# A change to a kernel

A Trainium2 kernel in Tile. Each change is traced through the code before it is run; then its result is given, and at the end why.

## The inputs

From the reference program:

~~~python
kernel_name = 'mk_xattn_ffn_d1_seqx_r4_a1f975'
~~~

The reference program's inputs, by name, type and shape:

~~~text
x: float32 [4, 512, 512]
ctx_1024: float32 [4, 512, 256]
L0_xattn_Wq: float32 [512, 512]
L0_xattn_bq: float32 [512]
L0_xattn_Wk: float32 [256, 512]
L0_xattn_bk: float32 [512]
L0_xattn_Wv: float32 [256, 512]
L0_xattn_bv: float32 [512]
L0_xattn_Wkv_dca: float32 [256, 1024]
L0_xattn_bkv_dca: float32 [1024]
L0_xattn_qn_w: float32 [32]
L0_xattn_qn_b: float32 [32]
L0_xattn_kn_w: float32 [32]
L0_xattn_kn_b: float32 [32]
L0_xattn_kn_dca_w: float32 [32]
L0_xattn_kn_dca_b: float32 [32]
L0_xattn_Wo: float32 [512, 512]
L0_xattn_bo: float32 [512]
L0_ffn_gate_w: float32 [64, 512]
L0_ffn_w_gate: float32 [64, 352, 512]
L0_ffn_w_up: float32 [64, 352, 512]
L0_ffn_w_down: float32 [64, 512, 352]
L0_ffn_sh_gate: float32 [704, 512]
L0_ffn_sh_up: float32 [704, 512]
L0_ffn_sh_down: float32 [512, 704]
~~~

## The kernel

This version passes the check below. Parts that the changes do not touch are left out, as marked.

~~~python
from contextlib import ExitStack
import concourse.bass as bass
import concourse.tile as tile
from concourse import mybir
from concourse.masks import make_identity, make_upper_triangular
from concourse._compat import with_exitstack
F32 = mybir.dt.float32
I32 = mybir.dt.int32
U32 = mybir.dt.uint32
AF = mybir.ActivationFunctionType
ALU = mybir.AluOpType
AX = mybir.AxisListType
P = 128
B, S, D = 4, 512, 512
SC, KD = 512, 256
DCA = 16
SM = SC - DCA
H, HD = 16, 32
NT = B * S // P
TB = S // P
NC = D // P
E, F, TOPK = 64, 352, 6
CAP = 2 * ((B * S * TOPK + E - 1) // E)
CT = CAP // P
NCOL = E * CT
Q = 32
NSLOT = E * CAP
FS = 704
FC = [(0, 128), (128, 128), (256, 96)]
FSC = [(i * P, min(P, FS - i * P)) for i in range((FS + P - 1) // P)]
SCALE = HD ** -0.5
LN_EPS, QK_EPS = 1e-5, 1e-6
WIDTHS = (160, 192, 224, 256, CAP)
HALF = P // 2
BEFORE = 2
FAR = float(1 << 20)
@with_exitstack
def xattn_moe_kernel(ctx, tc, a, out):
    nc = tc.nc
    const = ctx.enter_context(tc.tile_pool(name="const", bufs=1))
    keep = ctx.enter_context(tc.tile_pool(name="keep", bufs=1))
    dram = ctx.enter_context(tc.tile_pool(name="dram", bufs=1, space=bass.MemoryType.DRAM))
    h2_d = dram.tile([B * S, D], F32, name="h2_d")
    h2T_d = dram.tile([D, B * S], F32, name="h2T_d")
    list_d = [dram.tile([NSLOT, 1], I32, name=f"list_d{k}") for k in range(TOPK)]
    eo_d = dram.tile([NSLOT, D], F32, name="eo_d")
    acc = keep.tile([P, NT, D], F32, name="acc")
    ident = const.tile([P, P], F32, name="ident")
    make_identity(nc, ident)
    before = const.tile([P, P], F32, name="before")
    mhalf = const.tile([P, H], F32, name="mhalf")
    nc.gpsimd.memset(mhalf, -0.5)
    less_mean = const.tile([P, P], F32, name="less_mean")
    nc.gpsimd.memset(less_mean, 0.0)
    for r in range(NC):
        nc.gpsimd.memset(less_mean[r * HD:(r + 1) * HD, r * HD:(r + 1) * HD], -1.0 / HD)
    nc.gpsimd.tensor_tensor(less_mean, less_mean, ident, ALU.add)
    ones = const.tile([P, P], F32, name="ones")
    nc.gpsimd.memset(ones, 1.0)
    make_upper_triangular(nc, before, val=1.0, diag=False)
    expert_id = const.tile([P, E], F32, name="expert_id")
    nc.gpsimd.iota(expert_id, pattern=[[1, E]], base=0, channel_multiplier=0,
                   allow_small_or_imprecise_dtypes=True)
    token_id = const.tile([P, NT], I32, name="token_id")
    nc.gpsimd.iota(token_id, pattern=[[P, NT]], base=1, channel_multiplier=1)
    zero_i = const.tile([P, NCOL], I32, name="zero_i")
    nc.gpsimd.memset(zero_i, 0)
    slot_get = keep.tile([P, NT, TOPK], I32, name="slot_get")
    top_w = keep.tile([P, NT, TOPK], F32, name="top_w")
    taken = keep.tile([P, E], F32, name="taken")
    nc.gpsimd.memset(taken, 0.0)
    def layernorm_of(pool, src, tag):
        st = pool.tile([P, 6], F32, tag=tag + "_st", name=tag + "_st")
        nc.vector.bn_stats(st, src)
        mv = pool.tile([P, 2], F32, tag=tag + "_mv", name=tag + "_mv")
        nc.vector.bn_aggr(mv, st)
        ve = pool.tile([P, 1], F32, tag=tag + "_ve", name=tag + "_ve")
        nc.vector.tensor_scalar(ve, mv[:, 1:2], LN_EPS, None, ALU.add)
        r = pool.tile([P, 1], F32, tag=tag + "_r", name=tag + "_r")
        nc.gpsimd.tensor_tensor(r, ve, mhalf[:, :1], ALU.pow)
        return mv[:, 0:1], r
    slabs = ctx.enter_context(tc.tile_pool(name="slabs", bufs=8))
    def slab(*shape):
        n = 1
        for m in shape:
            n *= m
        names = "abc"[:len(shape)]
        return slabs.tile([P, NC * D], F32, tag="slab", name="slab")[:, :n].rearrange(
            f"p ({' '.join(names)}) -> p {' '.join(names)}", **dict(zip(names, shape)))
    sh_gu, sh_down = [], []
    def load_shared():
        for c in range(NC):
            sh_gu.append(slab(2 * FS))
            nc.sync.dma_start(sh_gu[-1], a["sh_guT"][c * P:(c + 1) * P, :])
        for f in range(0, len(FSC), 3):
            sh_down.append(slab(3, D))
            full = min(3, FS // P - f)
            nc.sync.dma_start(sh_down[-1][:, :full, :],
                              a["sh_downT"][f * P:(f + full) * P, :].rearrange("(c p) n -> p c n", p=P))
            if full < 3:
                nc.sync.dma_start(sh_down[-1][:FS % P, full, :], a["sh_downT"][(f + full) * P:, :])
    def shared(b, get):
        xT = slab(NC, S)
        nc.sync.dma_start(xT, h2T_d.rearrange("(c p) n -> p c n", p=P)[:, :, b * S:(b + 1) * S])
        yield
        hid = [get.hid() for _ in range(0, len(FSC), 3)]
        def product(dst, w0):
            for c in range(NC):
                nc.tensor.matmul(dst, sh_gu[c][:, w0:w0 + P], xT[:, c, :], start=c == 0, stop=c == NC - 1)
        for fc, (f0, fn) in enumerate(FSC):
            pg, pu = get.pair()
            product(pg, f0)
            if fn == P:
                product(pu, FS + FS % P + f0)
            else:
                pu = pg[fn:]
            yield
            sg = get.sg()
            nc.scalar.activation(sg[:fn], pg[:fn], AF.Silu)
            nc.vector.tensor_tensor(hid[fc // 3][:fn, fc % 3, :], sg[:fn], pu[:fn], ALU.mult)
            yield
        for m in range(TB):
            pd = get.pd()
            for fc, (f0, fn) in enumerate(FSC):
                nc.tensor.matmul(pd, hid[fc // 3][:fn, fc % 3, m * P:(m + 1) * P], sh_down[fc // 3][:fn, fc % 3, :],
                                 start=fc == 0, stop=fc == len(FSC) - 1)
            t = b * TB + m
            nc.vector.tensor_tensor(acc[:, t, :], pd, acc[:, t, :], ALU.add)
            yield
    swp = ctx.enter_context(tc.tile_pool(name="swp", bufs=1))
    lists = swp.tile([P, 2 * NCOL], I32, name="lists")
    kind_i = swp.tile([P, E], I32, name="kind_i")
    with ExitStack() as att:
        wts = att.enter_context(tc.tile_pool(name="wts", bufs=1))
        w2 = att.enter_context(tc.tile_pool(name="w2", bufs=2))
        small = att.enter_context(tc.tile_pool(name="small", bufs=4))
        ps_s = att.enter_context(tc.tile_pool(name="ps_s", bufs=2, space=bass.MemoryType.PSUM))
        ps_x = att.enter_context(tc.tile_pool(name="ps_x", bufs=2, space=bass.MemoryType.PSUM))
        ps_m = att.enter_context(tc.tile_pool(name="ps_m", bufs=1, space=bass.MemoryType.PSUM))
        ps_c = att.enter_context(tc.tile_pool(name="ps_c", bufs=1, space=bass.MemoryType.PSUM))
# ... lines 141 to 144 left out
        wo = wts.tile([P, NC, D], F32, name="wo")
        gate = wts.tile([P, NC, E], F32, name="gate")
        rows = {n: wts.tile([P, 1, D], F32, name=n) for n in ("bq", "bo")}
        rows.update((n, kv_rows[:, i]) for i, n in enumerate(("bk", "bv", "bkd", "bvd")))
        lnp = wts.tile([P, 6], F32, name="lnp")
        ydT = wts.tile([P, KD // P, B * DCA], F32, name="ydT")
        ys, xs = {}, {}
        def load_y(b, i):
            ys[b, i] = w2.tile([P, KD // P, P], F32, tag="yT", name="yT", bufs=6)
            nc.sync.dma_start(ys[b, i], a["ctxT"][b * SC // P + i])
        def load_x(t):
            xs[t] = w2.tile([P, NC, P], F32, tag="xT", name="xT")
            nc.sync.dma_start(xs[t], a["xT"][t])
        def load_residual(t):
            nc.sync.dma_start(acc[:, t, :], a["x"][t * P:(t + 1) * P, :])
        def load_w(dst, n):
            nc.sync.dma_start(dst, a[n].rearrange("(c p) n -> p c n", p=P))
        def load_row(n):
            nc.sync.dma_start(rows[n][:, 0, :], a[n].partition_broadcast(P))
        wqT = w2.tile([P, NC, SC], F32, tag="pr", name="pr")
        wksT = w2.tile([P, NC, SC], F32, tag="pr", name="pr").rearrange("p a b -> p (a b)").rearrange(
            "p (i c k) -> p i c k", i=2, c=NC)
        biasT = wts.tile([P, 3, NC], F32, name="biasT")
# ... lines 168 to 185 left out
        load_row("bo")
        for k in range(TOPK):
            nc.sync.dma_start(list_d[k].rearrange("(p c) o -> p (c o)", p=P), zero_i)
        load_residual(2)
# ... lines 190 to 192 left out
        def bank():
            return ps_x.tile([P, 512], F32, tag="x", name="x")
        def wide_bank():
            return ps_m.tile([P, 512], F32, tag="mm", name="mm")
        def transposes(src, n, m=P):
            tp = bank().rearrange("p (c n) -> p c n", n=P)
            for c in range(n):
                nc.tensor.transpose(tp[:, c, :m], src[:, c * P:(c + 1) * P], ident[:m, :m])
            return tp[:, :n, :m]
        def head_norm(put, ps, bias, j, rest, m=P, by=None, room=None):
            cen, sq = room or (w2.tile([P, D], F32, tag="hn_cen", name="hn_cen"),
                               w2.tile([P, D], F32, tag="hn_sq", name="hn_sq"))
            if by is None:
                nc.vector.tensor_tensor(cen[:m], ps[:m], bias[:m, 0, :], ALU.add)
            else:
                nc.vector.scalar_tensor_tensor(cen, ps, by, bias[:, 0, :], ALU.mult, ALU.add)
            if room:
                nc.scalar.activation(sq[:m], cen[:m], AF.Square)
            else:
                nc.gpsimd.tensor_tensor(sq[:m], cen[:m], cen[:m], ALU.mult)
            for _ in range(rest[0]):
                yield
            var = small.tile([P, H], F32, tag="hn_var", name="hn_var")
            nc.vector.tensor_reduce(var[:m], sq[:m].rearrange("p (h d) -> p h d", h=H), AX.X, ALU.add)
            nc.vector.tensor_scalar(var[:m], var[:m], 1.0 / HD, QK_EPS, ALU.mult, ALU.add)
            r = small.tile([P, H], F32, tag="hn_r", name="hn_r")
            nc.gpsimd.tensor_tensor(r[:m], var[:m], mhalf[:m], ALU.pow)
            if room:
                yield
            (nc.vector if room else nc.gpsimd).tensor_tensor(
                sq[:m].rearrange("p (h d) -> p h d", h=H), cen[:m].rearrange("p (h d) -> p h d", h=H),
                r[:m].unsqueeze(2).to_broadcast([m, H, HD]), ALU.mult)
# ... lines 225 to 227 left out
        def put_in(dst):
            return lambda tp, w, b: nc.scalar.activation(dst, tp, AF.Identity, bias=b, scale=w)
        def project(ps, lT, w, m=P, part=None):
            n = w.shape[1]
            for c in range(n) if part is None else range(part * n // 2, (part + 1) * n // 2):
                nc.tensor.matmul(ps[:m], lT[:, c, :], w[:, c, :], start=c == 0, stop=c == n - 1)
        vd = wts.tile([B * DCA, D], F32, name="vd")
        kTd = wts.tile([P, B, NC, NC * DCA], F32, name="kTd")
        nc.gpsimd.memset(kTd, 0.0)
        def put_tail_k(tp, w, b):
            for r in range(NC):
                at = slice(r * HD, (r + 1) * HD)
                nc.scalar.activation(kTd[at, :, :, r * DCA:(r + 1) * DCA],
                                     tp[at].rearrange("p g (b k) -> p b g k", b=B), AF.Identity, bias=b[at], scale=w[at])
        def context_tile(b, i, kT, kv):
# ... lines 243 to 250 left out
            project(pv, yT, wv)
            m = min(P, SM - i * P)
            nc.vector.tensor_tensor(kv[:m, i, :], pv[:m], rows["bv"][:m, 0, :], ALU.add)
            if m < P:
# ... lines 255 to 273 left out
        def tail_softmax(t, qT, made_tail):
            b = t // TB
            ps = bank()
            for g in range(NC):
                nc.tensor.matmul(ps[:, g * NC * DCA:(g + 1) * NC * DCA], qT[:, g, :], kTd[:, b, g, :],
                                 start=True, stop=True)
            s = ps[:, :H * DCA].rearrange("p (h k) -> p h k", h=H)
            nd = small.tile([P, H], F32, tag="nd", name="nd")
            nc.vector.tensor_reduce(nd, s, AX.X, ALU.max)
            pd, rd = made_tail[:2]
            nc.vector.tensor_tensor(pd, s, nd.unsqueeze(2).to_broadcast([P, H, DCA]), ALU.subtract)
            nc.scalar.activation(pd, pd, AF.Exp)
            yield
            nc.vector.tensor_reduce(rd, pd, AX.X, ALU.add)
            nc.vector.reciprocal(rd, rd)
        def scores(g, qT, kT):
            pss = []
            for r in range(NC):
                if r % 2 == 0:
                    pss.append(ps_s.tile([P, 2, SC], F32, tag="ps", name="ps"))
                nc.tensor.matmul(pss[-1][:, r % 2, :SM], qT[r * HD:(r + 1) * HD, g, :],
                                 kT[r * HD:(r + 1) * HD, g, :SM], start=True, stop=True)
            nm = small.tile([P, NC], F32, tag="nm", name="nm")
            return pss, nm
        def maximum(pss, nm, i):
            nc.vector.tensor_reduce(nm[:, 2 * i:2 * i + 2], pss[i][:, :, :SM], AX.X, ALU.max, negate=True)
        def exponentials(pr, pss, nm, sm, g, i):
            for r in (2 * i, 2 * i + 1):
                nc.scalar.activation(pr[:, r, :SM], pss[i][:, r % 2, :SM], AF.Exp, bias=nm[:, r:r + 1],
                                     accum_out=sm[:, g * NC + r:g * NC + r + 1])
        def mix_tail(pr, g, pd, rd, sm):
            hs = slice(g * NC, (g + 1) * NC)
            f = small.tile([P, NC], F32, tag="f", name="f")
            nc.vector.tensor_tensor(f, sm[:, hs], rd[:, hs], ALU.mult)
            nc.vector.tensor_tensor(pr[:, :, SM:], pd[:, hs, :], f.unsqueeze(2).to_broadcast([P, NC, DCA]),
                                    ALU.mult)
        def turned(pr, c):
            tp = bank().rearrange("p (h n) -> p h n", n=P)
            for r in range(NC):
                nc.tensor.transpose(tp[:, r, :], pr[:, r, c * P:(c + 1) * P], ident)
            return tp
        def copied(tp, engine):
            pT = w2.tile([P, NC, P], F32, tag="pT", name="pT", bufs=5)
            (engine.copy if engine is nc.scalar else engine.tensor_copy)(pT, tp)
            return pT
        def values(pc, g, c, pT, kv):
            for r in range(NC):
                h = g * NC + r
                nc.tensor.matmul(pc[r * HD:(r + 1) * HD, g, :], kv[:, c, h * HD:(h + 1) * HD], pT[:, r, :],
                                 start=c == 0, stop=c == SC // P - 1)
        def inverse_sums(sm):
            rs = small.tile([P, H], F32, tag="rs", name="rs")
            nc.vector.reciprocal(rs, sm)
            wide = w2.tile([P, H, HD], F32, tag="wide", name="wide", bufs=1)
            nc.gpsimd.tensor_copy(wide, rs.unsqueeze(2).to_broadcast([P, H, HD]))
            return wide
        def finish(t, pc, wide):
            pb = transposes(wide.rearrange("p h d -> p (h d)"), NC)
            rb = w2.tile([P, NC, P], F32, tag="rb", name="rb", bufs=1)
            nc.scalar.copy(rb, pb)
            cT = w2.tile([P, NC, P], F32, tag="cT", name="cT", bufs=1)
# ... lines 335 to 342 left out
            h2 = w2.tile([P, D], F32, tag="h2", name="h2")
# ... lines 344 to 348 left out
            hT = w2.tile([P, NC, P], F32, tag="hT", name="hT", bufs=1)
# ... lines 350 to 355 left out
            nm = small.tile([P, 1], F32, tag="r_nm", name="r_nm")
            nc.vector.tensor_reduce(nm, pl[:, :E], AX.X, ALU.max, negate=True)
            ex = small.tile([P, E], F32, tag="r_ex", name="r_ex")
            se = small.tile([P, 1], F32, tag="r_se", name="r_se")
# ... lines 360 to 362 left out
            top = small.tile([P, 8], F32, tag="r_top", name="r_top")
            nc.vector.max(top, ex)
            ti = small.tile([P, 8], U32, tag="r_ti", name="r_ti")
            nc.vector.max_index(ti, top, ex)
            tf = small.tile([P, 8], F32, tag="r_tf", name="r_tf")
            nc.vector.tensor_copy(tf, ti)
            hot = w2.tile([P, TOPK, E], F32, tag="r_hot", name="r_hot")
            nc.vector.tensor_tensor(hot, expert_id.unsqueeze(1).to_broadcast([P, TOPK, E]),
                                    tf[:, :TOPK].unsqueeze(2).to_broadcast([P, TOPK, E]), ALU.is_equal)
            goes = small.tile([P, E], F32, tag="r_goes", name="r_goes")
# ... lines 373 to 375 left out
            re = small.tile([P, 1], F32, tag="r_re", name="r_re")
            nc.vector.reciprocal(re, se)
            nc.vector.tensor_scalar(top[:, :TOPK], top[:, :TOPK], re, None, ALU.mult)
            ws = small.tile([P, 1], F32, tag="r_ws", name="r_ws")
            nc.vector.tensor_reduce(ws, top[:, :TOPK], AX.X, ALU.add)
            nc.vector.tensor_scalar(ws, ws, 1e-20, None, ALU.add)
            rw = small.tile([P, 1], F32, tag="r_rw", name="r_rw")
# ... lines 383 to 389 left out
            place = small.tile([P, TOPK], F32, tag="r_place", name="r_place")
            nc.vector.tensor_reduce(place, hot, AX.X, ALU.add)
            slot = small.tile([P, TOPK], F32, tag="r_slot", name="r_slot")
            nc.vector.scalar_tensor_tensor(slot, tf[:, :TOPK], float(CAP), place, ALU.mult, ALU.add)
            far = small.tile([P, TOPK], F32, tag="r_far", name="r_far")
            nc.vector.tensor_scalar(far, place, float(CAP), FAR, ALU.is_ge, ALU.mult)
            nc.vector.tensor_tensor(slot, slot, far, ALU.add)
            put = small.tile([P, TOPK], I32, tag="r_put", name="r_put")
            nc.vector.tensor_copy(put, slot)
            nc.vector.tensor_scalar(slot_get[:, t, :], slot, float(NSLOT - 1), None, ALU.min)
            has = small.tile([P, TOPK], F32, tag="r_has", name="r_has")
            nc.vector.tensor_scalar(has, slot, float(NSLOT), rw, ALU.is_lt, ALU.mult)
            nc.vector.tensor_tensor(top_w[:, t, :], top[:, :TOPK], has, ALU.mult)
            for k in range(TOPK):
                if k % 2 == 0:
                    yield
                nc.gpsimd.indirect_dma_start(
                    out=list_d[k][:, :],
                    out_offset=bass.IndirectOffsetOnAxis(ap=put[:, k:k + 1], axis=0),
                    in_=token_id[:, t:t + 1], in_offset=None,
                    bounds_check=NSLOT - 1, oob_is_err=False)
        def plan():
            rounds = [(r0, min(P, NCOL - r0)) for r0 in range(0, NCOL, P)]
            li = [w2.tile([P, TOPK, P], I32, tag="li", name="li") for _ in rounds]
            for l, (r0, rn) in zip(li, rounds):
                for k in range(TOPK):
                    nc.sync.dma_start(l[:rn, k, :], list_d[k].rearrange("(r p) o -> r (p o)", p=P)[r0:r0 + rn, :])
            total = bank()
            nc.tensor.matmul(total[:, :E], ones, taken, start=True, stop=True)
            over = swp.tile([P, len(WIDTHS) - 1, E], F32, name="over")
            for i, w in enumerate(WIDTHS[:-1]):
                nc.vector.tensor_scalar(over[:, i, :], total[:, :E], float(w), None, ALU.is_gt)
            kind_f = swp.tile([P, E], F32, name="kind_f")
# ... lines 423 to 425 left out
            lf = w2.tile([P, NC, P], F32, tag="pT", name="pT", bufs=5)
            for i, (r0, rn) in enumerate(rounds):
                nc.vector.tensor_reduce(lf[:rn, i, :], li[i][:rn].rearrange("p k n -> p n k"), AX.X, ALU.add)
            lx = w2.tile([P, NC, P], F32, tag="pT", name="pT", bufs=5)
            for i, (r0, rn) in enumerate(rounds):
                for h in range(2):
                    nc.vector.tensor_scalar(
# ... lines 433 to 435 left out
            tl = bank()[:, :2 * NCOL].rearrange("p (k r) -> p k r", k=2)
            for i, (r0, rn) in enumerate(rounds):
                for k in range(2):
                    nc.tensor.transpose(tl[:, k, r0:r0 + rn], lx[:rn, 2 * i + k, :], ident[:rn, :rn])
            none = swp.tile([P, 2, NCOL], F32, name="none")
# ... lines 441 to 443 left out
        def new_context():
            return slab(NC, SC), slab(SC // P, D)
        def new_query():
            return w2.tile([P, NC, P], F32, tag="qT", name="qT")
        def run(gens):
            left = []
            for g in gens:
                try:
                    next(g)
                    left.append(g)
                except StopIteration:
                    pass
            return left
        def new_tail():
            return (w2.tile([P, H, DCA], F32, tag="pd", name="pd"),
                    small.tile([P, H], F32, tag="rd", name="rd"), small.tile([P, H], F32, tag="sm", name="sm"))
        kvs, qTs, tail = {0: new_context()}, {}, {}
        def query(t):
            load_x(t)
            qTs[t] = new_query()
            tail[t] = new_tail()
            return query_tile(t, qTs[t], tail[t])
        def context(b, i):
            if i == 0:
                kvs[b] = new_context()
            return context_tile(b, i, *kvs[b])
        per_tile = 2 * NC
        owner = ("finish", "finish", "context", "context", "query", "query", None, None)
        begin = {}
        for t in range(2, NT):
            begin.setdefault((t - 2) * per_tile, []).append(("query", lambda t=t: query(t)))
        for b in range(1, B):
            for i in range(TB):
                begin.setdefault(((b - 1) * TB + i) * per_tile + (1 if i < TB - 1 else -3), []).append(
                    ("context", lambda b=b, i=i: context(b, i)))
        units = [(t, g) for t in range(NT) for g in range(NC)]
        step = [0]
        side = []
        def beside():
            side.extend((n, make()) for n, make in begin.pop(step[0], ()))
            last = owner[step[0] % per_tile]
            for part in sorted(side, key=lambda p: p[0] == last):
                if next(part[1], side) is side:
                    side.remove(part)
            step[0] += 1
        def load_batch(b):
            for i in range(SC // P):
                load_y(b, i)
            for tn in range(b * TB, (b + 1) * TB):
                load_residual(tn)
        engines = {mybir.EngineType.PE, mybir.EngineType.Activation, mybir.EngineType.DVE, mybir.EngineType.Pool}
        with tc.manual_schedule(engines=engines):
            wide = [ps_s.tile([P, 2, SC], F32, tag="ps", name="ps") for _ in range(2)]
            m_bank, c_bank = wide_bank(), ps_c.tile([P, NC, P], F32, tag="pc", name="pc").rearrange("p c n -> p (c n)")
            def centred(dst, wT, k):
                for g in range(NC):
                    nc.tensor.matmul(dst[:, g * P:(g + 1) * P], wT[:, g, k * P:(k + 1) * P], less_mean,
                                     start=True, stop=True)
                return dst
            def bias_row(n, i):
                ps = bank()
                for g in range(NC):
                    nc.tensor.matmul(ps[:, g * P:(g + 1) * P], biasT[:, i, g:g + 1].to_broadcast([P, P]), less_mean,
                                     start=True, stop=True)
                nc.scalar.copy(rows[n][:, 0, :], ps)
            bias_row("bk", 0)
            nc.scalar.copy(wk[:, 0, :], centred(m_bank, wksT[:, 0], 0))
# ... lines 511 to 513 left out
            sums = small.tile([P, NC], F32, tag="ce", name="ce")
            nc.vector.tensor_reduce(sums, wqT, AX.X, ALU.add)
            nc.vector.tensor_scalar(sums, sums, -1.0 / D, None, ALU.mult)
            kT, kv = kvs[0]
            k_banks = [wide[i // 2][:, i % 2, :] for i in range(TB)]
            k_steps = [head_norm(put_in(kT[:, :, i * P:(i + 1) * P]), k_banks[i], rows["bk"], 2, (1, 1),
                                 room=(acc[:, NT - 1 - i, :], acc[:, NT - 1 - TB - i, :])) for i in range(TB)]
            def key_product(i):
                project(k_banks[i], ys[0, i], wk)
            for i in range(2):
                nc.scalar.activation(wqT[:, i, :], wqT[:, i, :], AF.Identity, bias=sums[:, i:i + 1])
            key_product(0)
            next(k_steps[0])
# ... lines 527 to 529 left out
            for i in range(2, NC):
                nc.scalar.activation(wqT[:, i, :], wqT[:, i, :], AF.Identity, bias=sums[:, i:i + 1])
            _, r0 = layernorm_of(small, acc[:, 0, :], "ln1")
            bias_row("bkd", 1)
# ... lines 534 to 546 left out
            def query_start(t, r):
                qTs[t], tail[t] = new_query(), new_tail()
                project(m_bank, xs.pop(t), wq)
                return head_norm(put_in(qTs[t]), m_bank, rows["bq"], 0, (1, 1), by=r,
                                 room=(w2.tile([P, D], F32, tag="hn_cen", name="hn_cen"),
                                       w2.tile([P, D], F32, tag="hn_sq", name="hn_sq")))
# ... lines 553 to 562 left out
            tails = head_norm(put_tail_k, c_bank, rows["bkd"], 4, (1, 1), m,
                              room=(w2.tile([P, D], F32, tag="hn_cen", name="hn_cen"),
                                    w2.tile([P, D], F32, tag="hn_sq", name="hn_sq")))
# ... lines 566 to 573 left out
            pr = w2.tile([P, NC, SC], F32, tag="pr", name="pr")
            def value_product(ps, i):
                project(ps, ys.pop((0, i)), wv)
                rows_i = min(P, SM - i * P)
                nc.vector.tensor_tensor(kv[:rows_i, i, :], ps[:rows_i], rows["bv"][:rows_i, 0, :], ALU.add)
            for i in range(2):
                maximum(*new, i)
# ... lines 581 to 601 left out
            def second_query():
                yield from query1
                yield
                yield
                yield from tail_softmax(1, qTs[1], tail[1])
            side.append(("query", second_query()))
            for u, (t, g) in enumerate(units):
                b, i = divmod(t, TB)
                pd, rd, sm = tail[t]
                if g == 0:
                    pc = ps_c.tile([P, NC, P], F32, tag="pc", name="pc")
                    if i == 2 and b + 2 < B:
                        load_batch(b + 2)
                    if t == NT - 2:
                        load_shared()
                mix_tail(pr, g, pd, rd, sm)
                if g == NC - 1:
                    wide = inverse_sums(sm)
                pr_u = pr
                if u + 1 < len(units):
                    tn, gn = units[u + 1]
                    new = scores(gn, qTs[tn], kvs[tn // TB][0])
                    pr = w2.tile([P, NC, SC], F32, tag="pr", name="pr")
                pT = [copied(turned(pr_u, c), nc.scalar) for c in range(2)]
                if u + 1 < len(units):
                    maximum(*new, 0)
                    maximum(*new, 1)
# ... lines 629 to 631 left out
                pT.append(copied(turned(pr_u, 3), nc.vector))
                if u + 1 < len(units):
                    exponentials(pr, *new, tail[tn][2], gn, 1)
                for c in range(2):
# ... lines 636 to 643 left out
            class Here:
                hid = staticmethod(lambda: w2.tile([P, NC, SC], F32, tag="pr", name="pr")[:, :3, :])
                sg = staticmethod(lambda: w2.tile([P, NC, P], F32, tag="pT", name="pT", bufs=5).rearrange(
                    "p a b -> p (a b)"))
                pair = staticmethod(lambda: (lambda ps: (ps[:, 0, :], ps[:, 1, :]))(
                    ps_s.tile([P, 2, SC], F32, tag="ps", name="ps")))
                pd = staticmethod(lambda: ps_s.tile([P, 2, SC], F32, tag="ps", name="ps")[:, 0, :])
            def advance(steps, n):
                for _ in range(n):
                    next(steps, None)
            (_, oldest), (_, older), (_, newer) = side
            advance(oldest, 1)
            work = shared(0, Here)
            next(work)
            for n_older, n_newer in ((5, 2), (4, 0), (0, 3), (0, 2), (0, 4), (0, 2)):
                next(work)
                advance(older, n_older)
                advance(newer, n_newer)
                next(work)
            advance(newer, 4)
            lists_made = plan()
            for _ in range(TB):
                next(lists_made, None)
                next(work)
            for steps in (oldest, older, newer, lists_made, work):
                assert next(steps, None) is None
    ewp = ctx.enter_context(tc.tile_pool(name="ewp", bufs=2))
    m2 = ctx.enter_context(tc.tile_pool(name="m2", bufs=2))
    cgp = ctx.enter_context(tc.tile_pool(name="cgp", bufs=6))
    psum = ctx.enter_context(tc.tile_pool(name="psum", bufs=1, space=bass.MemoryType.PSUM))
    pa, ph, pg, pu, pl, pt, pd0, pd1 = (psum.tile([P, 512], F32, name=n)
                                        for n in ("pa", "ph", "pg", "pu", "pl", "pt", "pd0", "pd1"))
    class There:
        pairs, pds = [(pg, pu), (pa, pl)], [pd0, ph, pd1, pt]
        hid = staticmethod(lambda: m2.tile([P, CT, D], F32, tag="eo", name="eo"))
        sg = staticmethod(lambda: m2.tile([P, 512], F32, tag="sg", name="sg"))
        @classmethod
        def pair(cls):
            cls.pairs.append(cls.pairs.pop(0))
            return cls.pairs[-1]
        @classmethod
        def pd(cls):
            cls.pds.append(cls.pds.pop(0))
            return cls.pds[-1]
    def up_weights(e):
        wgu = ewp.tile([P, NC, 2 * F], F32, tag="wgu", name="wgu")
        nc.sync.dma_start(wgu, a["w_gu"][e])
        return wgu
    def down_weights(e):
        wd = ewp.tile([P, len(FC), D], F32, tag="wd", name="wd")
        nf = F // P
        nc.sync.dma_start(wd[:, :nf, :], a["w_down"][e, :nf * P, :].rearrange("(c p) n -> p c n", p=P))
        nc.sync.dma_start(wd[:F - nf * P, nf, :], a["w_down"][e, nf * P:, :])
        return wd
    def tokens(e):
        xg = m2.tile([P, 2 * CT, D // 2], F32, tag="xg", name="xg")
        if e < 2:
            nc.gpsimd.memset(xg, 0.0)
        for k in range(2 * CT):
            at = e * 2 * CT + k
            nc.gpsimd.indirect_dma_start(
                out=xg[:, k, :], out_offset=None, in_=h2_d.rearrange("t (h n) -> (t h) n", h=2),
                in_offset=bass.IndirectOffsetOnAxis(ap=lists[:, at:at + 1], axis=0),
                bounds_check=2 * B * S - 1, oob_is_err=False)
        return xg
    def turned_tokens(xg):
        xT = m2.tile([P, NC, CAP], F32, tag="xT", name="xT")
        half = P // 2
        for a in range(2):
            for s in range(2):
                nc.vector.transpose(
                    xT[s * half:(s + 1) * half].rearrange("p c (k a i) -> p k c a i", a=2, i=Q)[:, :, :, a, :],
                    xg[a * half:(a + 1) * half, :, s * P:(s + 1) * P].rearrange("p k (c d) -> p k c d", d=Q))
        return xT
    PE = mybir.EngineType.PE
    def by_width(kind, work, lo=0, hi=len(WIDTHS)):
        if hi - lo == 1:
            work(WIDTHS[lo])
            return
        mid = (lo + hi) // 2
        with tc.If(kind < mid) as cmp:
            by_width(kind, work, lo, mid)
        with cmp.Else():
            by_width(kind, work, mid, hi)
    f2, n2 = FC[-1]
    UP = F + n2 - HALF
    def gate_up_product(dst, w0, wgu, xT, lo, hi):
        for c in range(NC):
            nc.tensor.matmul(dst, wgu[:, c, w0:w0 + P], xT[:, c, lo:hi], start=c == 0, stop=c == NC - 1)
    TWO = (CT - 1) * P
    def gate_up_first(hid, wgu, xT, kind):
        def both(n):
            m = min(n, TWO)
            gate_up_product(pa[:, :m], 0, wgu, xT, 0, m)
            gate_up_product(pa[:, TWO:TWO + m], UP, wgu, xT, 0, m)
            for c in range(NC // 2):
                for i in range(2):
                    nc.tensor.matmul(ph[i * HALF:(i + 1) * HALF, :n], wgu[:, i * NC // 2 + c, UP + f2:UP + f2 + HALF],
                                     xT[:, i * NC // 2 + c, :n], start=c == 0, stop=c == NC // 2 - 1)
        by_width(kind, both)
        sg = m2.tile([P, 512], F32, tag="sg", name="sg")
        nc.scalar.activation(sg[:, :TWO], pa[:, :TWO], AF.Silu)
        nc.vector.tensor_tensor(hid[:, 0, :TWO], sg[:, :TWO], pa[:, TWO:], ALU.mult)
        uh = m2.tile([HALF, CAP], F32, tag="uh", name="uh", bufs=1)
        nc.scalar.copy(uh, ph[HALF:, :CAP])
        nc.vector.tensor_tensor(uh, uh, ph[:HALF, :CAP], ALU.add)
        return uh
    def gate_up_second(hid, wgu, xT, uh, kind):
        f0 = FC[1][0]
        m = CAP - TWO
        def both(n):
            if n > TWO:
                gate_up_product(pg[:, :m], 0, wgu, xT, TWO, CAP)
                gate_up_product(pu[:, :m], UP, wgu, xT, TWO, CAP)
            gate_up_product(pg[:, m:m + n], f0, wgu, xT, 0, n)
            gate_up_product(pu[:, m:m + n], UP + f0, wgu, xT, 0, n)
            gate_up_product(pl[:, :n], f2, wgu, xT, 0, n)
        by_width(kind, both)
        sg = m2.tile([P, 512], F32, tag="sg", name="sg")
        nc.scalar.activation(sg, pg, AF.Silu)
        nc.vector.tensor_tensor(hid.rearrange("p c n -> p (c n)")[:, TWO:TWO + 512], sg, pu, ALU.mult)
        sg = m2.tile([P, 512], F32, tag="sg", name="sg")
        nc.scalar.activation(sg[:n2, :CAP], pl[:n2, :CAP], AF.Silu)
        nc.vector.tensor_tensor(hid[HALF:n2, 2, :CAP], sg[HALF:n2, :CAP], pl[n2:, :CAP], ALU.mult)
        nc.vector.tensor_tensor(hid[:HALF, 2, :CAP], sg[:HALF, :CAP], uh, ALU.mult)
    def down(e, hid, wd, kind):
        eo = m2.tile([P, CT, D], F32, tag="eo", name="eo")
        rows = eo_d[e * CAP:(e + 1) * CAP, :]
        def part(pd, m, fc):
            fn = FC[fc][1]
            nc.tensor.matmul(pd, hid[:fn, fc, m * P:(m + 1) * P], wd[:fn, fc, :],
                             start=fc == 0, stop=fc == len(FC) - 1)
        def half(pd, i):
            for fc, (f0, fn) in enumerate(FC):
                for d in range(2):
                    nc.tensor.matmul(pd[d * HALF:(d + 1) * HALF, i * D // 2:(i + 1) * D // 2],
                                     hid[:fn, fc, P + i * HALF:P + (i + 1) * HALF],
                                     wd[:fn, fc, d * D // 2:(d + 1) * D // 2],
                                     start=fc == 0, stop=fc == len(FC) - 1)
        def little(dst, rows):
            nc.tensor.matmul(dst[:, :32], rows, wd[:, 0, :32], start=True, stop=True)
        half(pd1, 0)
        part(pd0, 0, 0)
        yield
        part(pd0, 0, 1)
        yield
        with tc.If(kind >= sum(w <= P + HALF for w in WIDTHS)) as over:
            half(pd1, 1)
            with tc.If(kind >= sum(w <= TWO for w in WIDTHS)) as over_two:
                for fc in range(len(FC)):
                    part(pt, 2, fc)
            with over_two.Else():
                little(pt, hid[:, 0, P:2 * P])
        with over.Else():
            little(pd1[:HALF, D // 2:], hid[:, 0, P:P + HALF])
        nc.scalar.copy(eo[:, 2, :], pt)
        nc.scalar.copy(eo[:, 1, :], pd1)
        for d in range(2):
            nc.sync.dma_start(rows[P:2 * P, d * D // 2:(d + 1) * D // 2].rearrange("(i p) n -> p i n", p=HALF),
                              eo[d * HALF:(d + 1) * HALF, 1, :].rearrange("p (i n) -> p i n", i=2))
        part(pd0, 0, 2)
        nc.scalar.copy(eo[:, 0, :], pd0)
        nc.sync.dma_start(rows.rearrange("(m p) n -> p m n", p=P)[:, ::2, :], eo[:, ::2, :])
        yield
    others = {b: shared(b, There) for b in range(1, B)}
    next(others[1])
    held = up_weights(0)
    wd = down_weights(0)
    for b in range(1, BEFORE):
        for _ in others[b]:
            pass
    for b in range(BEFORE, B):
        next(others[b])
    kinds = [nc.values_load(kind_i[0:1, e:e + 1], engines=[PE], min_val=0, max_val=len(WIDTHS) - 1,
                            skip_runtime_bounds_check_because="a sum of len(WIDTHS) - 1 comparisons")
             for e in range(E)]
    xg = {e: tokens(e) for e in range(2)}
    xT = turned_tokens(xg.pop(0))
    rest = iter(())
    up = {e: up_weights(e) for e in range(1, 2)}
    with tc.manual_schedule(engines=engines | {mybir.EngineType.SP}):
        for e in range(E):
            wgu, xT_e = held, xT
            hid = m2.tile([P, len(FC), CAP], F32, tag="ehid", name="ehid")
            uh = gate_up_first(hid, wgu, xT_e, kinds[e])
            if e + 2 < E:
                xg[e + 2] = tokens(e + 2)
            if e + 1 < E:
                xT = turned_tokens(xg.pop(e + 1))
            next(rest, None)
            gate_up_second(hid, wgu, xT_e, uh, kinds[e])
            next(rest, None)
            held = up.pop(e + 1, None)
            if e + 2 < E:
                up[e + 2] = up_weights(e + 2)
            next(rest, None)
            rest = down(e, hid, wd, kinds[e])
            if e + 1 < E:
                wd = down_weights(e + 1)
        for _ in rest:
            pass
        left = {t: TOPK + (t >= BEFORE * TB) for t in range(NT)}
        def added(t):
            left[t] -= 1
            if not left[t]:
                nc.sync.dma_start(out[t * P:(t + 1) * P, :], acc[:, t, :])
        spare = [m2.tile([P, 2 * CT, D // 2], F32, tag="xg", name="xg") for _ in range(2)]
        places = [None] * 6 + [x[:, 2 * c:2 * c + 2, :].rearrange("p k n -> p (k n)") for x in spare for c in range(CT)]
        gathered = []
        def gather(t, k):
            g = places[len(gathered) % len(places)]
            if g is None:
                g = cgp.tile([P, D], F32, tag="g", name="g")
            nc.gpsimd.indirect_dma_start(
                out=g[:, :], out_offset=None, in_=eo_d[:, :],
                in_offset=bass.IndirectOffsetOnAxis(ap=slot_get[:, t, k:k + 1], axis=0))
            gathered.append((t, k, g))
        def combine(rows):
            ready = iter(rows)
            for i in range(len(rows)):
                while len(gathered) < min(i + len(places), len(rows)):
                    gather(*next(ready))
                t, k, g = gathered[i]
                nc.vector.scalar_tensor_tensor(acc[:, t, :], g, top_w[:, t, k:k + 1], acc[:, t, :],
                                               ALU.mult, ALU.add)
                added(t)
                yield
        late = range(BEFORE, B)
        whole = [t for b in range(BEFORE) for t in range(b * TB, (b + 1) * TB)]
        tiles = []
        for i, b in enumerate(late):
            tiles += whole[i * len(whole) // len(late):(i + 1) * len(whole) // len(late)] + list(
                range(b * TB, (b + 1) * TB))
        sums = combine([(t, k) for t in tiles for k in range(TOPK)])
        slices = len(FSC) + TB
        behind = len(places) - 2
        done = 0
        for i, b in enumerate(late):
            for n, _ in enumerate(others[b]):
                if n < 2 * len(FSC):
                    if n % 2 == 0:
                        continue
                    step = i * slices + n // 2 + 1
                else:
                    m = n - 2 * len(FSC)
                    added(b * TB + m)
                    step = i * slices + len(FSC) + m + 1
                last = step == len(late) * slices
                while done < NT * TOPK * step // (len(late) * slices) - (behind // 2 if last else behind):
                    next(sums)
                    done += 1
        for _ in sums:
            pass
def kernel(**inputs):
    import numpy as np
    import concourse.bacc as bacc
    from concourse.bass_utils import run_bass_kernel_spmd
    i = {n: np.asarray(v) for n, v in inputs.items()}
    x_, f_ = "L0_xattn_", "L0_ffn_"
    def k_v(w):
        w = w.reshape(w.shape[:-1] + (H, 2, HD))
        return [w[..., j, :].reshape(w.shape[:-3] + (D,)) for j in range(2)]
    def experts(w):
        return w.reshape(E, F, 2, 2, NC, Q).transpose(0, 3, 2, 5, 4, 1).reshape(E, P, NC, F)
    host = {
        "x": i["x"].reshape(B * S, D),
        "xT": i["x"].reshape(NT, P, NC, P).transpose(0, 3, 2, 1),
        "ctxT": i["ctx_1024"].reshape(B * SC // P, P, KD // P, P).transpose(0, 3, 2, 1),
        "ctx_lastT": i["ctx_1024"][:, SM:].reshape(B * DCA, KD // P, P).transpose(2, 1, 0),
        "wo": i[x_ + "Wo"], "bo": i[x_ + "bo"],
        "gate_wT": i[f_ + "gate_w"].T,
        "w_down": i[f_ + "w_down"].transpose(0, 2, 1),
        "sh_gateT": i[f_ + "sh_gate"].T, "sh_upT": i[f_ + "sh_up"].T, "sh_downT": i[f_ + "sh_down"].T,
    }
    gate, up = experts(i[f_ + "w_gate"]), experts(i[f_ + "w_up"])
    f = FC[-1][0]
    host["w_gu"] = np.concatenate([gate, up[..., f + HALF:], up[..., :f + HALF]], axis=3)
    host["sh_guT"] = np.concatenate([host.pop("sh_gateT"), np.roll(host.pop("sh_upT"), FS % P, axis=1)], axis=1)
    wk, host["wv"] = k_v(np.concatenate([i[x_ + "Wk"], i[x_ + "Wv"]], axis=1))
    bk, host["bv"] = k_v(np.concatenate([i[x_ + "bk"], i[x_ + "bv"]]))
    wkd, host["wvd"] = np.split(i[x_ + "Wkv_dca"], 2, axis=1)
    bkd, host["bvd"] = np.split(i[x_ + "bkv_dca"], 2)
    for n, w in (("wkT", wk), ("wkdT", wkd), ("wqT", i[x_ + "Wq"])):
        host[n] = w.T.reshape(NC, P, -1).transpose(1, 0, 2)
    host["biasT"] = np.stack([bk, bkd, i[x_ + "bq"]]).reshape(3, NC, P).transpose(2, 0, 1)
    host["lnp"] = np.stack([np.tile(i[x_ + n], P // HD) for n in
                            ("qn_w", "qn_b", "kn_w", "kn_b", "kn_dca_w", "kn_dca_b")], axis=1)
    nc = bacc.Bacc("TRN2", target_bir_lowering=False, num_devices=1)
    arrays, aps = {}, {}
    for n, v in host.items():
        v = np.ascontiguousarray(v)
        arrays[f"in_{n}"] = v
        aps[n] = nc.dram_tensor(f"in_{n}", v.shape, mybir.dt.from_np(v.dtype), kind="ExternalInput").ap()
    out = nc.dram_tensor("out", (B * S, D), F32, kind="ExternalOutput").ap()
    with tile.TileContext(nc) as tc:
        xattn_moe_kernel(tc, aps, out)
    r = run_bass_kernel_spmd(nc, [arrays], core_ids=[0])
    return r.results[0]["out"].reshape(B, S, D)
~~~

## The check

Each version is built for the chip and then run in the instruction-level simulator with its race detector on. The run must end, and the outputs must be finite and agree with the reference within bounds. A version can fail by a data race, a semaphore race, a deadlock, NaN or inf, wrong values, a read of memory that it has not written, or a refusal by the build. The simulator fills memory that was never written with NaN and refuses most reads of bytes that still belong to an earlier tile. Tile gives a tile its slot at its first write; tiles of one tag take their slots in the order in which the code first writes them, while other ready work may be reordered; a deadlock over slots is found when the kernel is built.

## Change 1, to the kernel above

~~~diff
--- before.py
+++ after.py
@@ -32,7 +32,6 @@
 LN_EPS, QK_EPS = 1e-5, 1e-6
 WIDTHS = (160, 192, 224, 256, CAP)
 HALF = P // 2
-BEFORE = 2
 FAR = float(1 << 20)
 @with_exitstack
 def xattn_moe_kernel(ctx, tc, a, out):
@@ -669,10 +668,15 @@
                 assert next(steps, None) is None
     ewp = ctx.enter_context(tc.tile_pool(name="ewp", bufs=2))
     m2 = ctx.enter_context(tc.tile_pool(name="m2", bufs=2))
-    cgp = ctx.enter_context(tc.tile_pool(name="cgp", bufs=6))
+    latep = ctx.enter_context(tc.tile_pool(name="latep", bufs=2))
     psum = ctx.enter_context(tc.tile_pool(name="psum", bufs=1, space=bass.MemoryType.PSUM))
     pa, ph, pg, pu, pl, pt, pd0, pd1 = (psum.tile([P, 512], F32, name=n)
                                         for n in ("pa", "ph", "pg", "pu", "pl", "pt", "pd0", "pd1"))
+    class Late:
+        hid = staticmethod(lambda: latep.tile([P, 3, S], F32, tag="hid", name="hid"))
+        sg = staticmethod(lambda: There.sg())
+        pair = staticmethod(lambda: There.pair())
+        pd = staticmethod(lambda: There.pd())
     class There:
         pairs, pds = [(pg, pu), (pa, pl)], [pd0, ph, pd1, pt]
         hid = staticmethod(lambda: m2.tile([P, CT, D], F32, tag="eo", name="eo"))
@@ -805,14 +809,13 @@
         nc.scalar.copy(eo[:, 0, :], pd0)
         nc.sync.dma_start(rows.rearrange("(m p) n -> p m n", p=P)[:, ::2, :], eo[:, ::2, :])
         yield
-    others = {b: shared(b, There) for b in range(1, B)}
+    others = {b: shared(b, There if b > 1 else Late) for b in range(1, B)}
     next(others[1])
     held = up_weights(0)
     wd = down_weights(0)
-    for b in range(1, BEFORE):
-        for _ in others[b]:
-            pass
-    for b in range(BEFORE, B):
+    for _ in range(2 * len(FSC)):
+        next(others[1])
+    for b in range(2, B):
         next(others[b])
     kinds = [nc.values_load(kind_i[0:1, e:e + 1], engines=[PE], min_val=0, max_val=len(WIDTHS) - 1,
                             skip_runtime_bounds_check_because="a sum of len(WIDTHS) - 1 comparisons")
@@ -842,20 +845,21 @@
                 wd = down_weights(e + 1)
         for _ in rest:
             pass
-        left = {t: TOPK + (t >= BEFORE * TB) for t in range(NT)}
+        left = {t: TOPK + (t >= TB) for t in range(NT)}
         def added(t):
             left[t] -= 1
             if not left[t]:
                 nc.sync.dma_start(out[t * P:(t + 1) * P, :], acc[:, t, :])
-        spare = [m2.tile([P, 2 * CT, D // 2], F32, tag="xg", name="xg") for _ in range(2)]
-        places = [None] * 6 + [x[:, 2 * c:2 * c + 2, :].rearrange("p k n -> p (k n)") for x in spare for c in range(CT)]
+        places = []
+        for _ in range(2):
+            x = m2.tile([P, 2 * CT, D // 2], F32, tag="xg", name="xg").rearrange("p k n -> p (k n)")
+            w = ewp.tile([P, NC, 2 * F], F32, tag="wgu", name="wgu").rearrange("p c f -> p (c f)")
+            places += [y[:, i * D:(i + 1) * D] for y, n in ((x, CT), (w, NC * 2 * F // D)) for i in range(n)]
         gathered = []
         def gather(t, k):
             g = places[len(gathered) % len(places)]
-            if g is None:
-                g = cgp.tile([P, D], F32, tag="g", name="g")
             nc.gpsimd.indirect_dma_start(
-                out=g[:, :], out_offset=None, in_=eo_d[:, :],
+                out=g, out_offset=None, in_=eo_d[:, :],
                 in_offset=bass.IndirectOffsetOnAxis(ap=slot_get[:, t, k:k + 1], axis=0))
             gathered.append((t, k, g))
         def combine(rows):
@@ -868,32 +872,28 @@
                                                ALU.mult, ALU.add)
                 added(t)
                 yield
-        late = range(BEFORE, B)
-        whole = [t for b in range(BEFORE) for t in range(b * TB, (b + 1) * TB)]
-        tiles = []
-        for i, b in enumerate(late):
-            tiles += whole[i * len(whole) // len(late):(i + 1) * len(whole) // len(late)] + list(
-                range(b * TB, (b + 1) * TB))
-        sums = combine([(t, k) for t in tiles for k in range(TOPK)])
-        slices = len(FSC) + TB
+        def slices():
+            for m in range(TB):
+                next(others[1])
+                added(TB + m)
+                yield
+            for b in range(2, B):
+                for n, _ in enumerate(others[b]):
+                    if n >= 2 * len(FSC):
+                        added(b * TB + n - 2 * len(FSC))
+                    elif n % 2 == 0:
+                        continue
+                    yield
+        def tiles_of(b):
+            return list(range(b * TB, (b + 1) * TB))
+        sums = combine([(t, k) for b in (0, 2, 1, 3) for t in tiles_of(b) for k in range(TOPK)])
+        last = TB + 2 * (len(FSC) + TB) - 1
         behind = len(places) - 2
         done = 0
-        for i, b in enumerate(late):
-            for n, _ in enumerate(others[b]):
-                if n < 2 * len(FSC):
-                    if n % 2 == 0:
-                        continue
-                    step = i * slices + n // 2 + 1
-                else:
-                    m = n - 2 * len(FSC)
-                    added(b * TB + m)
-                    step = i * slices + len(FSC) + m + 1
-                last = step == len(late) * slices
-                while done < NT * TOPK * step // (len(late) * slices) - (behind // 2 if last else behind):
-                    next(sums)
-                    done += 1
-        for _ in sums:
-            pass
+        for step, _ in enumerate(slices(), 1):
+            while done < min(NT * TOPK, NT * TOPK * step // last - (behind if step < last else 0)):
+                next(sums)
+                done += 1
 def kernel(**inputs):
     import numpy as np
     import concourse.bacc as bacc
~~~

### Trace

1. Hunks in order.
- `BEFORE` is removed.
- Pool `cgp` (six [P, 512] fp32 tiles) gives way to `latep` (two [P, 3, 512] tiles, tag `hid`).
- Class `Late` takes `hid` from `latep` and takes `sg`, `pair` and `pd` from `There`.
- `others[1]` uses `Late` and is advanced 1 + 12 times before the experts instead of to its end. This touches banks `pd0, ph, pd1, pt`, `acc` tiles 4 to 7 and tag `slab`.
- `left` counts a shared add for every t ≥ 4.
- `places` is cut from two `xg` and two `wgu` tiles, and `gather` loses the `cgp` branch.
- `slices()`, the batch order (0, 2, 1, 3), `last` and a new pacing loop replace the old tail.

2. Constants. CAP = 2·((2048·6 + 63)//64) = 384, CT = 3, TWO = 256, len(FSC) = 6, TB = 4, NT = 16. The mean number of tokens per expert is 12288/64 = 192.

3. SBUF space. `cgp` held 6 × 2048 = 12288 bytes per partition, and `latep` holds 2 × 6144 = 12288. The `xg` and `wgu` tiles reuse existing tags at their existing sizes, so the total is unchanged.

4. Where does `others[1]` stop? `shared` yields once after the `xT` load, twice per `fc` (12 in all), then once per `m` (4). After 13 calls it rests at the last yield of the `fc` loop. The block `pd = get.pd()`, with its matmuls and the add into `acc`, has not run. Its four trips now run in `slices()`, after all 64 experts.

5. Which banks are written before expert 0? `pair()` rotates `[(pg, pu), (pa, pl)]`. fc 0, 2 and 4 get (pg, pu), and fc 1, 3 and 5 get (pa, pl). At fc 0 and fc 1, `product` writes 128 partitions × 512 columns into each bank of the pair. So `pg`, `pu`, `pa` and `pl` are wholly written under their own names. The full-width reads `Silu` of `pg`, `pa[:, TWO:]` and `pl[:n2, :CAP]` therefore stay covered.

6. The other four banks. In the passing version batch 1 ran to its end, and `pd()` handed out `pd0`, `ph`, `pd1`, `pt` for m = 0 to 3. Each received a [128, 512] product before the experts. After the change nothing writes them between `psum.tile(...)` and expert 0. Does the expert code read more of them than it writes itself?

7. Bank `ph`. In `gate_up_first`, `both(n)` writes `ph[i * HALF:(i + 1) * HALF, :n]` with n = WIDTHS[kind], one of 160, 192, 224, 256, 384. After `by_width` come `nc.scalar.copy(uh, ph[HALF:, :CAP])` and `tensor_tensor(uh, uh, ph[:HALF, :CAP], ALU.add)`, and both read columns 0 to 383 whatever the kind. For expert 0 with n = 192, columns 192 to 383 have no writer under the name `ph`. Only n = 384 covers them.

8. When is n = 384? The lines that fill `kind_i` lie in the part of `plan` that is left out. The printed lines give `over[:, i, :]` as count > 160, 192, 224, 256, and the `values_load` call describes the kind as "a sum of len(WIDTHS) - 1 comparisons". Kind 4 needs more than 256 tokens at expert 0, a third above the mean. At 256 tokens or fewer the read in step 7 touches unwritten columns.

9. What do those columns hold? The attention pools took 2 × 2 banks (`ps_s`), 2 (`ps_x`), 1 (`ps_m`) and 1 (`ps_c`). The Trainium skill, "PSUM — Partial Sum Buffer", gives eight banks of 2 KiB per partition, so `ph` lies on a bank that attention tiles used. Those tiles were written to at least column 495 (`:SM` = 496 for scores, 512 for the others). Columns n to 383 thus still belong to an earlier tile, and the simulator refuses such a read instead of returning NaN.

10. Banks `pd1` and `pt` in `down(0)`. `half(pd1, 0)` writes columns 0 to 255 on both partition halves. For kind < 2 the `Else` branch writes only `pd1[:HALF, 256:288]`, yet `nc.scalar.copy(eo[:, 1, :], pd1)` reads all 512 columns. `pt` is filled only for kind ≥ 4. For kind 2 or 3 `little` writes 32 columns of it, and for kind < 2 nothing. `nc.scalar.copy(eo[:, 2, :], pt)` reads the whole bank. These are the same fault, met later, because `down(0)` advances during expert 1. `pd0` is filled across 512 columns by `part(pd0, 0, 0)` with `start` set, before its copy.

11. Slots of `slab` (8). `sh_gu` holds 4 and `sh_down` holds 2. The `xT` of batch 1 is last read in the `fc` loop, which still ends before the experts. The `xT` tiles of batches 2 and 3 then fill slots 7 and 8, and no cycle forms.

12. The `hid` tiles of batch 1. Two tiles in a pool of two live through the expert loop with no other user of the tag. The down product reads `hid[1][:64, 2, :]` for fc 5, exactly the rows written there. Tag `eo` is used by batch 2's `hid` after expert 63's store, and by batch 3's after batch 2's down matmuls, which are traced earlier.

13. `places`. Each pass yields 3 slices of `x` (1536 columns) and 2816//512 = 5 slices of `w` (columns up to 2560), so 16 places in all and `behind` = 14. Both `wgu` slots are free once `gate_up_second` of experts 62 and 63 has read them, and both `xg` slots after `turned_tokens`. At trip i the gathers run up to index i + 15, whose place (i − 1) mod 16 was read at trip i − 1, already traced. Each place is an SBUF destination written whole by the GpSimd gather before the VectorE read.

14. Pacing. `slices()` yields 4 + 10 + 10 = 24 steps and `last` = 23. Step 1 gives 4 − 14 < 0, so no combine runs. Step 12 gives 50 − 14 = 36. Step 22 gives 91 − 14 = 77. Step 23 gives 96, and step 24 gives min(96, 100) = 96. `combine` yields 96 times, each after its add, so every row is added without exhausting the generator.

15. `left`. Tiles 0 to 3 need 6 calls of `added`, and tiles 4 to 15 need 7. `added(TB + m)` follows the add of `others[1]`, and `added(b * TB + n - 12)` follows those of batches 2 and 3. Tile 15 gets its seventh call at step 24, so each `out` store is traced after its last add.

16. Weighing. Space, slots, places, pacing and output counts close on printed lines. The moved down product of batch 1 was the only full writer of `ph`, `pd1` and `pt` before the experts. The first read affected is `nc.scalar.copy(uh, ph[HALF:, :CAP])` at expert 0, then the VectorE add from `ph`, then the copies of `pt` and `pd1`. The fault holds on every schedule unless expert 0 receives more than 256 tokens, in which case all three banks are covered. The forecast is a refused read of PSUM bytes that still belong to an attention tile.

Verdict before the run: it reads memory that it has not written, or goes out of bounds (chance of passing: 7 in 100).

### Result

The version read memory that it had not written, or went out of bounds.

~~~text
RuntimeError: Attempt to read data for psum tensor ph_7159 (id: 591) accessed memory that's potentially conflicting with
  - ps_6992 (line 648, id: 581)
~~~

## Trying a fix

Steps 7 and 9 found this: `ph_7159` is the bank `ph`, and `ps_6992`, to which line 648 belongs, is a tile of `ps_s`. A repair must write whole banks before expert 0, including `pd1` and `pt` of step 10.

~~~diff
--- before.py
+++ after.py
@@ -816,4 +816,6 @@
     for _ in range(2 * len(FSC)):
         next(others[1])
+    for unwritten in (ph, pd1, pt):
+        nc.vector.memset(unwritten, 0.0)
     for b in range(2, B):
         next(others[b])
~~~

Each memset covers 128 partitions by 512 fp32 columns, so later wide reads of `ph`, `pd1` and `pt` find finite bytes of their own tile. `pd0` and the four pair banks are already covered. The matmuls still set `start`, so the zeros join no sum, and no space is added. What remains is a hidden fault in the new tail, in its `places` or `slices()`, whose counts close in steps 13 to 15. Chance of passing: 88 in 100.

The patched version passed the check.

The run shows that once the three banks are written the check finds no other fault; the patched version was not run on a chip. The patch gives the wide reads written bytes through three VectorE writes that wait for attention's banks, and keeps the whole change. It only quiets the check, because by the code the unwritten columns reach no output either way. No run tested `pd1` and `pt` alone. "must write whole banks before expert 0" is too strong: `ph` is read to column 383, and writes before `down(0)` would serve `pd1` and `pt`.

## Why change 1 failed

The rule is the check's: for most reads, every byte a tile's reader takes needs a writer under that tile's own name. Before the change, `get.pd()` in batch 1's down product supplied it for every branch of `by_width`.

By the code only the checker objects. The Trainium skill, "PSUM — Partial Sum Buffer", says bytes a matmul does not write keep their old data, here likely finite products. These columns feed only `eo_d` rows of unused slots. Such a row is gathered only as `NSLOT - 1` on overflow, where `has` makes the weight zero.

The trace in hindsight. Steps 6 and 7 decided it. Step 9 is false in "512 for the others": the `bank()` tile in `tail_softmax` gets 256 columns and `total` gets 64. The owner named is likely batch 0's `Here.pair` tile, whose products are 512 wide. Step 8 rested on left-out lines of `plan`. The result settles that doubt: at n = 384 expert 0 would have covered every column read from `ph`, so its n was at most 256. The second place, in step 10, was not reached; the patched version clears `pt` and `pd1` too.

To carry over. When a change moves or removes work that ran before a loop, list the long-lived tiles that the work first wrote. Check whether the loop reads any byte of them that nothing else has written by then, on every run-time branch.
